# A change to a kernel

A Trainium2 kernel in raw Bass. Each change is traced through the code before it is run; then its result is given, and at the end why.

## The inputs

From the reference program:

~~~python
kernel_name = 'mk_gnn_preln_d4_gnn_r8_87c4cf'
~~~

The reference program's inputs, by name, type and shape:

~~~text
x: float32 [6250, 128]
src: int32 [206250]
dst: int32 [206250]
edge_attr_128: float32 [206250, 128]
edge_attr_2: float32 [206250, 2]
edge_weight: float32 [206250]
L1_gnn_mW1: float32 [258, 128]
L1_gnn_mb1: float32 [128]
L1_gnn_mW2: float32 [128, 128]
L1_gnn_mb2: float32 [128]
L1_gnn_uW1: float32 [256, 128]
L1_gnn_ub1: float32 [128]
L1_gnn_uW2: float32 [128, 128]
L1_gnn_ub2: float32 [128]
L1_gnn_gamma: float32 [128]
L1_gnn_beta: float32 [128]
L2_gnn_weight: float32 [128, 128]
L2_gnn_bias: float32 [128]
L3_gnn_W1: float32 [3, 128, 128]
L3_gnn_b1: float32 [3, 128]
L3_gnn_g1: float32 [3, 128]
L3_gnn_be1: float32 [3, 128]
L3_gnn_W2: float32 [3, 128, 128]
L3_gnn_b2: float32 [3, 128]
L3_gnn_g2: float32 [3, 128]
L3_gnn_be2: float32 [3, 128]
~~~

## The kernel

This version passes the check below. Parts that the changes do not touch are left out, as marked.

~~~python
from contextlib import ExitStack
import concourse.bass as bass
from concourse import mybir
FP32 = mybir.dt.float32
I32 = mybir.dt.int32
ALU = mybir.AluOpType
ACT = mybir.ActivationFunctionType
ENG = mybir.EngineType
NODES = 6250
EDGES = 206250
F = 128
P = 128
BLOCKS = -(-NODES // P)
LAST = NODES - (BLOCKS - 1) * P
TILES = -(-EDGES // P)
TAIL = EDGES - (TILES - 1) * P
SG = -(-(TILES + BLOCKS - 1) // P)
TROWS = SG * P
STEPS = TROWS
U = 16
QUAD = 4
QUADS = U // QUAD
AHEAD = 2 * QUAD
BODIES = STEPS // U
SLOTS = 8
PARTS = 3
KA = 2 * PARTS * PARTS
STAGED = 1 + 4 * BODIES
# ... lines 29 to 36 left out
WPB = P // WN
# ... lines 38 to 49 left out
NP = BLOCKS * P
# ... lines 51 to 57 left out
QN = STEPS // QUAD
SHARE = EDGES // NODES + 1
MARGIN = 10
DONE = [min(-(-(SHARE * b + SHARE + MARGIN) // QUAD), QN) for b in range(BLOCKS)]
# ... lines 62 to 65 left out
POSITIONS = QN + LAG["support"] + 4
EWN = 6
def group_schedule():
    groups = [(c, d) for c in range(EARLY_CHUNKS) for d in range(BLOCKS)]
    ready = [DONE[(c + 1) * CHUNK - 1] + LAG["support"] + 1 for c in range(EARLY_CHUNKS)]
    at, k = [], 0
    for m in range(QN):
        for u in ((1, 3) if m % 2 == 0 or k >= (EARLY_CHUNKS - 2) * BLOCKS else (2,)):
            if k < len(groups) and m >= ready[groups[k][0]]:
                at.append(m * QUAD + u)
                k += 1
    at += [STEPS + v for v in range(len(groups) - k)]
    return groups, at
# ... lines 79 to 85 left out
def position_of(step):
    return step // QUAD if step < STEPS else QN + (step - STEPS) // 2
def steps_of(m):
    if m < QN:
        return list(range(m * QUAD, (m + 1) * QUAD))
    return [step for step in (STEPS + (m - QN) * 2, STEPS + (m - QN) * 2 + 1) if step < STEPS + EXTRA]
# ... lines 92 to 107 left out
assert WCH * WGC == WG and BODIES * U == STEPS and CHUNKS * CHUNK + 1 == BLOCKS and CHUNKS % 2 == 0 and TROWS >= TILES
def build_gnn(nc, x, rec, dst_rows, ends, sup_ends, attr128, attr2, mW1, mb1, mW2, mb2, uW1, ub1, uW2, ub2, gamma, beta,
              W2g, bias2g, L3W1T, L3b1, L3g1, L3be1, L3W2T, L3b2, L3g2, L3be2, out):
    ctx = ExitStack()
    with ctx:
        def sb(name, shape, dt=FP32):
            return ctx.enter_context(nc.sbuf_tensor(name, shape, dt))
        def sem(name):
            return ctx.enter_context(nc.semaphore(name))
        flag_tab = nc.dram_tensor("flag_tab", (1, 1), I32).ap()
        weight_mat = nc.dram_tensor("weight_mat", (BLOCKS, P, NP), FP32).ap()
        count_mat = nc.dram_tensor("count_mat", (BLOCKS, P, NP), BF16).ap()
        step_tab = nc.dram_tensor("step_tab", (2, AHEAD + TROWS), I32).ap()
        body_tab = nc.dram_tensor("body_tab", (2, BODIES + 1, 32), I32).ap()
        blk_row, start_row = body_tab[0], body_tab[1]
# ... lines 123 to 126 left out
        X = sb("X", [P, BLOCKS, F])
        H = sb("H", [P, BLOCKS, F])
        ACC = sb("ACC", [P, BLOCKS, 2 * F + 1])
        T1 = sb("T1", [P, BLOCKS, F])
        BIG = sb("BIG", [P, 2 * NP])
        HT = BIG[:, 0:NP]
        T2 = BIG[:, NP:2 * NP]
        def of_big(at, n):
            return BIG[:, at:at + n], at + n
        G_, at = of_big(0, U * F)
        HE_, at = of_big(at, U * (2 * F + 1))
        DT_, at = of_big(at, 2 * QUAD * P)
        D_, at = of_big(at, U * P)
        RELB_, at = of_big(at, U * P // 2)
        A18_, at = of_big(at, U * P // 2)
        assert at == 11280
        G = G_.rearrange("p (s f) -> p s f", f=F)
        HE = HE_.rearrange("p (s f) -> p s f", f=2 * F + 1)
        DT = DT_.rearrange("p (s f) -> p s f", f=QUAD * P)
# ... lines 146 to 151 stand in the diff
        WT = REL_WT[:, TROWS:2 * TROWS]
        IDX = sb("IDX", [P, QUADS, QUAD], I32)
        T1f = T1[:, :, :].rearrange("p b f -> p (b f)")
        ACCf = ACC[:, :, :].rearrange("p b f -> p (b f)")
        LO = T1f[:, 0:WINDOWS // 2].bitcast(BF16)
        CODE = T1f[:, WINDOWS // 2:WINDOWS].bitcast(BF16)
        WW = BIG[:, 2 * NP - WINDOWS:2 * NP]
        TD = ACCf[:, 0:WG * SUP]
        RB = ACCf[:, 0:WG * WN * RUN * 3].rearrange("p (g j c r) -> p g j c r", j=WN, c=RUN, r=3)
        TJ = BIG[:, 0:WGC * SUPS].rearrange("p (k c) -> p k c", c=SUPS)
        DLBI = BIG[:, WGC * SUPS:(WGC + 1) * SUPS].bitcast(I32)
        DLB = BIG[:, (WGC + 1) * SUPS:(WGC + 2) * SUPS]
        LOF = BIG[:, 0:WG * P].rearrange("p (g j c) -> p g j c", j=WN, c=HALF)
        CODEF = BIG[:, WG * P:2 * WG * P].rearrange("p (g j c) -> p g j c", j=WN, c=HALF)
        WF = T1f[:, NP - WG * P:NP].rearrange("p (g j c) -> p g j c", j=WN, c=HALF)
        HOT = (1 + PARTS) * HW * WPAD // 2
        OH1_, at = of_big(NP, HOT)
        WST_, at = of_big(at, 2 * (2 + PARTS) * WPB * 2)
        assert at <= 2 * NP - WINDOWS
# ... lines 171 to 175 left out
        WST = WST_.bitcast(BF16).rearrange("p (a k w j) -> p a k w j", a=2, k=2 + PARTS, w=WPB)
# ... lines 177 to 188 left out
        NODE = sb("NODE", [P, 12, F])
# ... lines 190 to 200 left out
        def early(n, dt=FP32):
            at, taken[0] = taken[0], taken[0] + n
            assert taken[0] <= 12 * F
            return NODEf[:, at:at + n].bitcast(dt) if dt != FP32 else NODEf[:, at:at + n]
        ident = sb("ident", [P, P])
        iota = sb("iota", [P, P])
        iotai = T1[:, 1, :].bitcast(I32)
        ones = sb("ones", [P, P])
        epsc = sb("epsc", [P, 1])
        mW1s = sb("mW1s", [P, 2 * F])
        wc = sb("wc", [P, F])
        w18 = sb("w18", [P, F], BF16)
        wpart = [early(F // 2, BF16) for k in range(PARTS)]
        wmask = sb("wmask", [P, PARTS + 1])
        mW2s = sb("mW2s", [P, F])
        uW1s = sb("uW1s", [P, 2, F])
        uW2s = sb("uW2s", [P, F])
        Wgs = sb("Wgs", [P, F])
        lw1 = sb("lw1", [P, F])
        lw2 = sb("lw2", [P, F])
        bc = {}
        for n in ("mb1", "mb2", "ub2", "gamma", "beta", "bias2g", "g2", "be2"):
            bc[n] = sb("bc_" + n, [P, F])
        ub1c = sb("ub1c", [P, 1])
# ... lines 225 to 228 left out
        g1c = sb("g1c", [P, LAYERS])
        be1c = sb("be1c", [P, LAYERS])
        w2i = early(WG, I32)
        wnode = early(WN * WG).rearrange("p (j g) -> p j g", g=WG)
        tw = early(WG)
        twi = early(WG, I32)
        wstart = early(WN * WG, I32).rearrange("p (j g) -> p j g", g=WG)
        held = early(WN * WG).rearrange("p (j g) -> p j g", g=WG)
        over = early(WG)
        flag = sb("flag", [1, 1], I32)
# ... lines 239 to 245 left out
        dlasti = early(SG, I32)
        dlast = early(SG)
        svec = sb("svec", [P, SG])
        sveci = early(SG, I32)
# ... lines 250 to 253 left out
        tsi = early(SG, I32)
        bsi = early(SG, I32)
        esi = early(SG, I32)
        es2i = early(SG, I32)
        ST = sb("ST", [P, BLOCKS, 6])
        MV = sb("MV", [P, BLOCKS, 2])
        rstd = sb("rstd", [P, BLOCKS])
        nmr = sb("nmr", [P, BLOCKS])
        rcnt = sb("rcnt", [P, BLOCKS])
        cn = sb("cn", [P, BLOCKS])
# ... lines 264 to 274 left out
        step_rows_out, regs_in = sem("step_rows_out"), sem("step_regs_in")
# ... lines 276 to 300 left out
        y_ps, y_normed, y_scaled, yn_ready = sem("y_in_psum"), sem("y_normed"), sem("y_scaled"), sem("y_plus_h_ready")
        h_shifted, gelu_done = sem("h_shifted"), sem("layer_out_ready")
        out_ready, out_stored = sem("out_ready"), sem("out_stored")
        z_sum, y_sum = sem("z_with_bias"), sem("y_with_bias")
        attr_moved, rest_step = sem("attr_sums_moved"), sem("h_rest_step")
        dlb_in = sem("tile_ends_in")
        tw_ready, wstart_ready = sem("window_tile_ready"), sem("window_start_ready")
        chunk_in = [sem(f"window_chunk_then_gathered_rows_in{k}") for k in range(WCH)]
        wcode_ready, wturned, wcopied = sem("window_rows_ready"), sem("window_rows_turned"), sem("window_table_copied")
        td_counted = sem("window_tiles_counted")
        over_ready, over_ps, flag_ready, flag_out = sem("overfull_ready"), sem("overfull_in_psum"), sem("flag_ready"), sem("flag_stored")
        hot_ready, hot_plain = sem("window_onehots_ready"), sem("window_plain_onehots_ready")
        part_staged = sem("block_weight_part_staged")
        group_ps, group_out, count_out = sem("group_in_psum"), sem("group_weights_copied"), sem("group_counts_copied")
        mat_out = [sem(f"matrix_block_stored{k}") for k in range(2)]
        cblk_in = [sem(f"count_block_in{k}") for k in range(3)]
        wsum_ps, wsum_used, csum_ps, osum_ready = sem("dense_sum_ready"), sem("dense_sum_used"), sem("count_sum_ready"), sem("out_sum_ready")
        ws_ready = sem("block_weights_staged")
        csum_part = sem("count_sum_part_added")
        part1, part2, part3 = sem("h_part1_ready"), sem("h_rest1_ready"), sem("h_part2_ready")
# ... lines 321 to 327 stand in the diff
        t_std, xr_used = sem("t_std_ready"), sem("x_row_used")
        xn_aggr, xn_std, xn_norm, newh = sem("new_x_mean_var_ready"), sem("new_x_std_ready"), sem("new_x_scale_ready"), sem("new_h_ready")
        counts_ready, node_step, t_aggr = general_sum, general_hot, general_staged
        means_ready, node_ps, node_free, dsum_ps, dsum_free = s_ready, sT_ps, aT_ps, u_ps, sup_ps
        xrow_in = [agg_ps, o_ps]
        ew_in = general_gathered[0:EWN]
        fw_first_in, fw_in = general_out, [general_gathered[EWN], general_gathered[EWN + 1], general_init]
        gathered, GATHERED0 = chunk_in[0:QUADS], 16 * WGC * (WN + 1)
        attr_in = [sem(f"attr_in{k}") for k in range(QUADS)]
        copied = (hT_sb, p_sb, q_sb, sT_sb, agg_sb, aT_sb, u_sb, o_sb, sup_sb)
        def chunks(eng, body):
            with eng.Fori(0, CHUNKS // 2) as i:
                body(i * 2, CHUNK, 0)
                body(i * 2 + 1, CHUNK, 1)
            body(CHUNKS, 1, 0)
        def chunks_of_pe(body):
            for c in range(C1):
                body(c, CHUNK if c < CHUNKS else 1, c % 2)
        def pipeline(eng, lag, values, position):
            got = values(0, U)
            for q in range(QUADS):
                position(0, q, got, lambda part, q=q: q >= part)
            with eng.Fori(1, BODIES) as i:
                got = values(i, U)
                for q in range(QUADS):
                    position(i, q, got, lambda part: True)
            if lag:
                got = values(BODIES, lag * QUAD)
                for q in range(lag):
                    position(BODIES, q, got, lambda part, q=q: q < part)
        def due(n, name, body):
            b = BLOCK_DONE.get(n - LAG[name])
            if b is not None:
                body(b)
        def wait_alone(eng, signal, value):
            eng.wait_ge(signal, value)
            eng.sem_inc(waits_passed, 1)
        def node_store(eng, dram, array, signal):
            eng.dma_start(dram[0:(BLOCKS - 1) * P, :].rearrange("(b p) f -> p b f", p=P),
                          array[:, 0:BLOCKS - 1, :]).then_inc(signal, 16)
            eng.dma_start(dram[(BLOCKS - 1) * P:NODES, :], array[0:LAST, BLOCKS - 1, :]).then_inc(signal, 16)
# ... lines 369 to 374 stand in the diff
            return array[:, bass.ds(c * CHUNK, nb), :]
        def cols(array, c, nb):
            return array[:, bass.ds(c * CHUNK * P, nb * P)]
        def bank(pair, par, nb):
            return PS[pair + par][:, 0:nb * P]
        def bank3(pair, par, nb):
            return bank(pair, par, nb).rearrange("p (b f) -> p b f", f=F)
        def block_pairs(eng, body):
            with eng.Fori(0, BLOCKS // 2) as i:
                body(i * 2, 0, i)
                body(i * 2 + 1, 1, i)
            body(BLOCKS - 1, 0, BLOCKS // 2)
        def staggered(eng, stages):
            head = -(-max(lag for lag, _ in stages) // 2) + 1
            def apart(b):
                for lag, body in stages:
                    if 0 <= b - lag < BLOCKS:
                        body(b - lag, (b - lag) % 2, (b - lag) // 2)
            for b in range(2 * head):
                apart(b)
            with eng.Fori(head, BLOCKS // 2) as i:
                for u in range(2):
                    for lag, body in stages:
                        body(i * 2 + (u - lag), (u - lag) % 2, i + (u - lag) // 2)
            for b in range(BLOCKS - 1, BLOCKS + max(lag for lag, _ in stages)):
# ... lines 400 to 410 left out
        def counts(start, *order):
            table, n = {}, start
            for t in range(UPDATE_SLOTS):
                for name, lag in order:
                    if 0 <= t - lag < C1:
                        n += 1
                        table[name, t - lag] = n
            return table
        def slot(t, lag, body):
            c = t - lag
# ... lines 421 to 436 left out
        def flag_of(engine, eng):
            eng.wait_ge(flag_out, 16)
            return nc.values_load(flag_tab[0:1, 0:1], engines=[engine], min_val=0, max_val=P * (WN * WG + BLOCKS))
# ... lines 440 to 448 left out
        block = ctx.enter_context(nc.Block())
        @block.sync
        def _(sp):
# ... lines 452 to 454 left out
            sp.wait_ge(acc_ready, 1)
            sp.dma_start(X[0:LAST, BLOCKS - 1, :], x[(BLOCKS - 1) * P:NODES, :]).then_inc(x_in, 16)
            for to, of in ((mW1s[:, 0:F], mW1[0:F, :]), (mW1s[:, F:2 * F], mW1[F:2 * F, :]),
                           *((wc[j * 6 + c * 3:j * 6 + c * 3 + 3, :], mW1[2 * F + c:2 * F + c + 1, :].broadcast_to([3, F])) for j in range(PARTS) for c in range(2)),
                           (mW2s[:, :], mW2), (uW1s[:, 0, :], uW1[0:F, :]), (uW1s[:, 1, :], uW1[F:2 * F, :]), (uW2s[:, :], uW2),
                           (Wgs[:, :], W2g), (bc["mb1"][:, :], mb1.partition_broadcast(P)), (bc["mb2"][:, :], mb2.partition_broadcast(P)),
                           (bc["ub2"][:, :], ub2.partition_broadcast(P)), (bc["gamma"][:, :], gamma.partition_broadcast(P)),
                           (bc["beta"][:, :], beta.partition_broadcast(P)), (bc["bias2g"][:, :], bias2g.partition_broadcast(P)),
                           (ub1c[:, :], ub1.rearrange("(f a) -> f a", a=1))):
                if to.tensor is wc:
                    sp.wait_ge(a18_clear, 1)
                sp.dma_start(to, of).then_inc(weights_in, 16)
            sp.wait_ge(consts, 7)
            sp.dma_start(step_tab[:, 0:AHEAD], iotai[0:2, 0:AHEAD]).then_inc(step_rows_out, 16)
            sp.wait_ge(steps_ready, 1)
            sp.dma_start(step_tab[0, AHEAD:].rearrange("(g p) -> p g", p=P), bsi[:, :], allow_slow_non_contiguous=True).then_inc(step_rows_out, 16)
            sp.dma_start(step_tab[1, AHEAD:].rearrange("(g p) -> p g", p=P), esi[:, :], allow_slow_non_contiguous=True).then_inc(step_rows_out, 16)
            sp.wait_ge(step_rows_out, 48)
            for k in range(2):
# ... lines 474 to 479 stand in the diff
            sp.dma_start(flag_tab, flag[:, :]).then_inc(flag_out, 16)
            overfull = flag_of(ENG.SP, sp)
            def store_block(b, par, i):
                sp.wait_ge(group_out, (b + 1) * GROUPS + BANKS)
                sp.dma_start(weight_mat[b, :, :], WB[par]).then_inc(mat_out[par], 16)
                sp.dma_start(count_mat[b, :, :], CB[par]).then_inc(mat_out[par], 16)
            def store_blocks():
                block_pairs(sp, store_block)
                sp.wait_ge(mat_out[0], 32 * 25)
                sp.wait_ge(mat_out[1], 32 * 24)
            def load_counts():
                def load(l, b, k):
                    sp.dma_start(CIN[k], count_mat[b, :, :]).then_inc(cblk_in[k], 16)
                sp.wait_ge(fin_ps, FIN0 + BLOCKS)
                load(0, 1, 1)
                for l in range(LAYERS):
                    if l:
                        sp.wait_ge(csum_ps, l * BLOCKS)
                        load(l, 2, 0)
                        sp.wait_ge(csum_ps, l * BLOCKS + 2)
                        load(l, 3, 1)
                    with sp.Fori(2 if l else 1, BLOCKS // 2) as i:
                        for par in range(2):
                            sp.wait_ge(csum_ps, l * BLOCKS + (i * 2 + par - 1))
                            load(l, i * 2 + par, par)
                    sp.wait_ge(csum_ps, l * BLOCKS + BLOCKS - 2)
                    load(l, BLOCKS - 1, 0)
                    if l + 1 < LAYERS:
                        if l == 0:
                            sp.wait_ge(attr_moved, C1)
                            sp.wait_ge(parts_ready, C1)
                        load(l + 1, 0, 2)
                        sp.wait_ge(csum_ps, l * BLOCKS + BLOCKS - 1)
                        load(l + 1, 1, 1)
            def general_table(array, signal, count):
                wait_alone(sp, signal, count)
                node_store(sp, tables[0], array, general_out)
# ... lines 517 to 523 stand in the diff
                sp.wait_ge(p_sb, hi + 1)
# ... lines 525 to 531 stand in the diff
                for u in range(q * QUAD, (q + 1) * QUAD):
                    sp.dma_start(HE[:, u, F:2 * F], attr128[bass.ds(first[u], P), :]).then_inc(attr_in[q], 16)
            def edge_window(k):
                c, d = GROUPS_OF[k]
                if k >= EWN:
                    sp.wait_ge(sum_ready, GROUP_STEP[k - EWN] + 1)
                sp.dma_start(EW[k % EWN], weight_mat[d, :, c * CHUNK * P:(c + 1) * CHUNK * P]).then_inc(ew_in[k % EWN], 16)
            def x_row(b):
                if b >= 2:
                    sp.wait_ge(xr_used, b - 1)
                sp.dma_start(X_ROW[b % 2], x_tab[b * P:(b + 1) * P, :]).then_inc(xrow_in[b % 2], 16)
            def final_window(w):
                slot = w if w < FW_FIRST else FW_FIRST + (w - FW_FIRST) % 3
                n = min(2, BLOCKS - 2 * w)
                sp.dma_start(FW[slot][:, 0:n * FSRC * P].rearrange("p (d s) -> p d s", d=n),
                             weight_mat[2 * w:2 * w + n, :, LAST_SRC * P:NP].rearrange("d p s -> p d s")).then_inc(
                    fw_first_in if w < FW_FIRST else fw_in[slot - FW_FIRST], 16)
            def edge_loads():
                sp.wait_ge(table_out, TABLE_PIECES * 16)
                sp.wait_ge(x_stored_in, STORED)
                first = None
# ... lines 553 to 559 stand in the diff
                        edge_window(k)
                    due(n, "x_row", x_row)
                sp.wait_ge(sum_ready, STEPS)
                for w in range(FW_FIRST + 1):
                    final_window(w)
                sp.wait_ge(sum_ready, STEPS + EXTRA)
                final_window(FW_FIRST + 1)
                sp.wait_ge(node_free, ALL_NODE_USES)
                sp.wait_ge(xr_used, BLOCKS)
                final_window(FW_FIRST + 2)
                for w in range(FW_FIRST + 3, FWINS):
                    if w == FWINS - 5:
                        sp.dma_start(CIN[0], count_mat[0, :, :]).then_inc(cblk_in[0], 16)
                    sp.wait_ge(fin_ps, FIN0 + 2 * (w - 3) + 2)
                    final_window(w)
            def general_loads():
                with sp.Fori(0, BODIES) as i:
                    first = registers(ENG.SP, start_row, i, EDGES - P)
                    for q in range(0, QUADS, 2):
                        attr_rows(i, q, first)
# ... lines 580 to 601 left out
        @block.gpsimd
        def _(pool):
# ... lines 604 to 615 left out
            for j in range(WCH):
                pool.wait_ge(tw_ready, j + 1)
                for g in chunk_of(j):
                    pool.indirect_dma_start(TD[:, g * SUP:(g + 1) * SUP].bitcast(I32), None, dst_rows, bass.IndirectOffsetOnAxis(ap=twi[:, g:g + 1], axis=0)
                                            ).then_inc(chunk_in[j], 16)
            pool.wait_ge(steps_ready, 1)
            for g in range(SG):
                pool.indirect_dma_start(RS[:, g, :, :].rearrange("p c r -> p (c r)").bitcast(I32), None, rec.rearrange("t c r -> t (c r)"),
# ... lines 624 to 628 left out
            for j in range(WN):
                for k in range(WCH):
                    pool.wait_ge(wstart_ready, j * WCH + k + 1)
                    for g in chunk_of(k):
                        pool.indirect_dma_start(RB[:, g, j, :, :].rearrange("p c r -> p (c r)").bitcast(I32), None, rec.rearrange("t c r -> (t c) r"),
# ... lines 634 to 637 left out
            def staged_block(b, par, i):
                at = bass.ds(b * WPB, WPB)
                over4 = lambda flat: flat.rearrange("p (w a) -> p w a", a=1).broadcast_to([P, WPB, 4])
                first = lambda k: WST[:, par, k, :, 0]
                wait_alone(pool, hot_ready, (b + 1) * HOTS)
                pool.tensor_copy(WST[:, par, 0, :, :], over4(LO[:, at]))
                pool.tensor_copy(WST[:, par, 1, :, :], over4(CODE[:, at]))
                pool.tensor_copy(WST[:, par, 2, :, :], over4(WW[:, at])).then_inc(part_staged, 1)
                wait_alone(pool, part_staged, b * 5 + 1)
                pool.tensor_tensor(WS[:, 0, :], WW[:, at], first(2), ALU.subtract).then_inc(part_staged, 1)
# ... lines 648 to 650 left out
                pool.tensor_tensor(WS[:, 1, :], WS[:, 0, :], first(3), ALU.subtract).then_inc(part_staged, 1)
# ... lines 652 to 655 left out
            def staged_blocks():
                block_pairs(pool, staged_block)
                pool.wait_ge(wsum_ps, BLOCKS + 2)
# ... lines 659 to 662 left out
            def gathers(table, at, staged, slots, done):
                stage(0, 0, staged)
                with pool.Fori(0, BODIES) as i:
                    for q in range(QUADS):
                        stage(i * U + (q + 1) * QUAD, (q + 1) % QUADS, staged)
                        pool.wait_ge(staged, at * STAGED + (i * 4 + q + 1))
                        wait_alone(pool, slots, at * STEPS + (i * U + (q + 1) * QUAD))
# ... lines 670 to 673 left out
                wait_alone(pool, staged, (at + 1) * STAGED)
            def general(at):
                wait_alone(pool, general_out, (at + 1) * 32)
                gathers(tables[0], at, general_staged, general_slots, general_gathered)
            overfull = flag_of(ENG.Pool, pool)
# ... lines 679 to 684 left out
            def edge_gathers():
                for n in range(QN):
                    quad_gathers(n // QUADS, n % QUADS)
                wait_alone(pool, staged, QN)
# ... lines 689 to 691 left out
            def general_edges():
                with pool.Fori(0, BODIES) as i:
                    for q in range(QUADS):
                        quad_gathers(i, q)
                wait_alone(pool, staged, QN)
# ... lines 697 to 720 left out
            def next_parts():
                pool.wait_ge(fin_ps, FIN0 + BLOCKS)
# ... lines 723 to 746 left out
        @block.scalar
        def _(act):
# ... lines 749 to 795 left out
            act.sem_inc(wsum_used, 2)
            def group_copies(b, par, i):
                act.wait_ge(mat_out[par], i * 32)
                act.wait_ge(wsum_ps, b + 1)
# ... lines 800 to 811 left out
            overfull = flag_of(ENG.Activation, act)
# ... lines 813 to 831 left out
                act.dma_start(A18[0:KA, q, :].rearrange("k (u e) -> k u e", e=P),
                              at_tab[bass.ds(step, QUAD), :, :].rearrange("u k e -> k u e")).then_inc(a18_in[q], 16)
            def attr_rows(i, q):
                first = registers(ENG.Activation, start_row, i, EDGES - P, -q * QUAD, QUAD)
                act.wait_ge(slots_free, i * U + (q + 1) * QUAD)
                for u in range(QUAD):
                    act.dma_start(HE[:, q * QUAD + u, F:2 * F], attr128[bass.ds(first[u], P), :]).then_inc(attr_in[q], 16)
            def act_quad(i, q, more):
                act.wait_ge(rows_added, i * QUADS + (q + 1))
                if more:
                    stage(i * U + (q + QUADS) * QUAD, q)
                hidden = HE[:, q * QUAD:(q + 1) * QUAD, 0:F]
                act.activation(hidden, hidden, ACT.Relu).then_inc(relu_done, 1)
                if q % 2 == 0:
                    attr_rows(i, q + 1)
                if more:
                    load_quad(i * U + (q + QUADS) * QUAD, q)
            act.wait_ge(idx_free, 1)
            for q in range(QUADS):
                stage(q * QUAD, q)
# ... lines 852 to 858 stand in the diff
                def body(c, nb):
                    own = slice(c * CHUNK, c * CHUNK + nb)
                    act.wait_ge(aggr_done, aggregated(c))
                    act.activation(rstd[:, own], MV[:, own, 1], ACT.Sqrt, bias=epsc[:, 0:1]).then_inc(std_ready, 1)
                return body
            def h_turned(c, nb):
                act.wait_ge(hT_ps, HT_PS["old", c])
                act.activation(cols(HT, c, nb), PS[0][:, 0:nb * P], ACT.Copy).then_inc(hT_sb, 1)
            def s_turned(c, nb):
                act.wait_ge(sT_ps, c + 1)
                act.activation(cols(T2, c, nb), PS[1][:, 0:nb * P], ACT.Copy).then_inc(sT_sb, 1)
            def agg_turned(c, nb):
                act.wait_ge(aT_ps, c + 1)
                act.activation(cols(T2, c, nb), PS[3][:, 0:nb * P], ACT.Copy).then_inc(aT_sb, 1)
            def upd_hidden(c, nb):
                act.wait_ge(u_ps, c + 1)
                act.activation(cols(T2, c, nb), PS[4][:, 0:nb * P], ACT.Relu, bias=ub1c[:, 0:1]).then_inc(u_sb, 1)
            def t_normed(c, nb):
                act.wait_ge(norm_ready, NORM["t", c])
                for b in range(c * CHUNK, c * CHUNK + nb):
# ... lines 879 to 888 left out
            def general_way():
                with act.Fori(0, BODIES - 1) as i:
                    for q in range(QUADS):
                        act_quad(i, q, True)
                for q in range(QUADS):
                    act_quad(BODIES - 1, q, False)
# ... lines 895 to 955 left out
            def edge_way():
                for n in range(POSITIONS):
                    if n < QN:
                        act_quad(n // QUADS, n % QUADS, n < QN - QUADS)
# ... lines 960 to 971 left out
            for l in range(LAYERS):
                done = lambda v, l=l: l * BLOCKS + (v + 1)
                def turned_sum(v, par, _):
# ... lines 975 to 977 left out
                def gelu_z(v, par, _):
# ... lines 979 to 981 left out
                def std_z(v, par, _):
                    act.wait_ge(z_aggr, done(v))
                    act.activation(rstd[:, par:par + 1], MV[:, par, 1:2], ACT.Sqrt, bias=epsc[:, 0:1]).then_inc(z_std, 1)
                def std_y(v, par, _):
                    act.wait_ge(y_aggr, done(v))
                    act.activation(rstd[:, 2 + par:3 + par], MV[:, 2 + par, 1:2], ACT.Sqrt, bias=epsc[:, 0:1]).then_inc(y_std, 1)
                def layer_out(v, par, _):
# ... lines 989 to 991 left out
        @block.tensor
        def _(pe):
# ... lines 994 to 1033 left out
            def block_products(b, par):
                lead, share = 2, 7
                def some(q):
                    if q == lead:
                        pe.wait_ge(group_out, (b + 1) * GROUPS + BANKS)
                        pe.wait_ge(wsum_used, b + 1)
                    if q >= lead:
                        for h in range((q - lead) * share // 2, (q - lead + 1) * share // 2):
                            mm = pe.matmul(PS[6 + par][:, 0:F], WB[par][:, h * P:(h + 1) * P], H[:, h, :], start=(h == 0), stop=(h == BLOCKS - 1))
                        if q == GROUPS - 1:
                            mm.then_inc(wsum_ps, 1)
# ... lines 1045 to 1054 left out
            overfull = flag_of(ENG.PE, pe)
            def step_sums(at):
                with pe.Fori(0, BODIES) as i:
                    for u in range(U):
                        pe.wait_ge(general_gathered[u % SLOTS], (at * BODIES + i) * 32 + 16 * (u // SLOTS + 1))
                        pe.wait_ge(general_hot, at * STEPS + (i * U + u + 1))
# ... lines 1061 to 1081 left out
            pe.sem_inc(wsum_ps, 2)
            pe.wait_ge(h_ready, C1)
            two_ways(pe, overfull, built_blocks, lambda: step_sums(0))
            def turn_h(c, nb, par):
                pe.wait_ge(h_ready, C1 + 1 + c)
                pe.wait_ge(hT_sb, c)
                for j in range(nb):
                    mm = pe.transpose(PS[par][:, j * P:(j + 1) * P], H[:, c * CHUNK + j, :], ident[:, :])
                mm.then_inc(hT_ps, 1)
            def pq(c, nb, par):
                pe.wait_ge(hT_sb, c + 2)
                pe.wait_ge(p_sb, c)
                pe.wait_ge(q_sb, c)
                for j in range(nb):
                    lhs = HT[:, bass.ds((c * CHUNK + j) * P, P)]
                    pe.matmul(PS[2 + par][:, j * P:(j + 1) * P], lhs, mW1s[:, 0:F], start=True, stop=True)
                    mm = pe.matmul(PS[4 + par][:, j * P:(j + 1) * P], lhs, mW1s[:, F:2 * F], start=True, stop=True)
                mm.then_inc(p_ps, 1)
            for c, nb, par in sizes():
                turn_h(c, nb, par)
# ... lines 1102 to 1108 stand in the diff
                pe.wait_ge(a18_in[q], (i + 1) * 16)
                if again_:
                    pe.wait_ge(rows_added, i * QUADS + (q - 1))
                for u in range(QUAD):
                    to = PS[q % 2][:, u * F:(u + 1) * F]
                    pe.matmul(to, DT[:, q % 2, u * P:(u + 1) * P], T1[:, b[q * QUAD + u], :], start=True, stop=False)
                    mm = pe.matmul(to, A18[:, q, u * P:(u + 1) * P], w18[:, :], start=False, stop=True)
                mm.then_inc(pre_ps, 1)
            def hidden_ready(i, q):
                pe.wait_ge(relu_done, i * QUADS + (q + 1))
                pe.wait_ge(onehot_ready, i * QUADS + (q + 1))
                pe.wait_ge(attr_in[q % QUADS], (i + q // QUADS + 1) * 16 * QUAD)
            def edge_sum(step, k, u):
                pe.wait_ge(slots_free, step + (1 + U - QUAD))
                return pe.matmul(PS[4 + u][:, 0:2 * F + 1], D[k * QUAD + u], HE[:, k * QUAD + u, :], start=True, stop=True)
            def pe_quad(i, q, b, on):
                if on(0):
                    edge_rows(i, q, b, on(2))
                if on(1):
                    hidden_ready(i, q - 1)
# ... lines 1129 to 1177 left out
            def general_way():
                pipeline(pe, 1, lambda i, n: registers(ENG.PE, blk_row, i, BLOCKS - 1, 0, n) if n == U else None, pe_quad)
# ... lines 1180 to 1224 left out
                    mm = pe.matmul(PS[4 + u][:, 3 * F:4 * F], EW[k % EWN][:, j * P:(j + 1) * P], T1[:, c * CHUNK + j, :], start=(j == 0), stop=(j == CHUNK - 1))
                return mm
            def final_products():
                pe.wait_ge(node_free, ALL_NODE_USES)
                for d in range(BLOCKS):
                    c, w = d // CHUNK, d // 2
                    slot_ = w if w < FW_FIRST else FW_FIRST + (w - FW_FIRST) % 3
                    if d == 0:
                        pe.wait_ge(fw_first_in, 16 * FW_FIRST)
                    if d % 2 == 0 and w >= FW_FIRST:
                        pe.wait_ge(fw_in[slot_ - FW_FIRST], 16 * ((w - FW_FIRST) // 3 + 1))
                    if d % CHUNK == 0 and c >= 2:
                        pe.wait_ge(fin_free, FIN0 + c - 1)
                    for j in range(FSRC):
                        mm = pe.matmul(PS[c % 2][:, d % CHUNK * F:(d % CHUNK + 1) * F], FW[slot_][:, (d % 2 * FSRC + j) * P:(d % 2 * FSRC + j + 1) * P],
                                       T1[:, LAST_SRC + j, :], start=(j == 0), stop=(j == FSRC - 1))
                    mm.then_inc(fin_ps, 1)
            def edge_way():
                got = None
# ... lines 1244 to 1250 stand in the diff
                    due(n, "new_turned", turned_new_h)
                    due(n, "out", block_out)
                    due(n, "hidden", block_hidden)
                    due(n, "agg_turned", turned_agg)
                    due(n, "agg", block_agg)
                    due(n, "turned", turned_rows)
                    if 1 <= n <= QN:
                        hidden_ready(i, q - 1)
                    if n >= 1:
                        for step in steps_of(n - 1):
                            if step < STEPS:
                                mm = edge_sum(step, (n - 1) % QUADS, step % QUAD)
                            else:
                                pe.wait_ge(slots_free, step + (1 + U - QUAD))
                            if step in GROUP_AT:
                                mm = weight_group(GROUP_AT[step], step % QUAD)
                            mm.then_inc(sum_ready, 1)
                final_products()
            two_ways(pe, overfull, edge_way, general_way)
# ... lines 1270 to 1290 left out
            def node_products(l, b):
                for lag, body in stages(l):
                    if 0 <= b - lag < BLOCKS:
                        body(b - lag, (b - lag) % 2)
            def count_products(l, par, k, first, last):
                for h in range(first, last):
# ... lines 1297 to 1304 left out
            def first_layer_start():
                pe.wait_ge(cblk_in[0], 16)
                pe.wait_ge(fin_free, FIN0 + C1)
# ... lines 1308 to 1312 left out
            def next_layer_start(l):
# ... lines 1314 to 1316 left out
                for n, (first, last) in enumerate(((0, 15), (15, 30), (30, lead))):
                    pe.wait_ge(parts_ready, known + last)
                    count_products(l, 1, 1, first, last)
# ... lines 1320 to 1329 left out
            def dense_layers():
                for l in range(LAYERS):
# ... lines 1332 to 1338 left out
                    with pe.Fori(3, BLOCKS // 2) as i:
                        for par in range(2):
                            products(l, i * 2 + par, par, i + 1)
                            for lag, body in stages(l):
                                body(i * 2 + (par - lag), (par - lag) % 2)
# ... lines 1344 to 1347 left out
            def general_layers():
                for l in range(LAYERS):
                    step_sums(l + 2)
                    staggered(pe, tuple((lag, lambda v, par, _, body=body: body(v, par)) for lag, body in stages(l)))
            pe.wait_ge(layer_in, LAYERS * 128)
            two_ways(pe, overfull, dense_layers, general_layers)
        @block.vector
        def _(dve):
# ... lines 1356 to 1417 left out
            dve.tensor_scalar(es[:, :], ts[:, :], float(P), float(EDGES - P), ALU.mult, ALU.min)
# ... lines 1419 to 1425 left out
            for k in range(WCH):
                dve.wait_ge(chunk_in[k], 16 * WGC)
                for n in range(WGC):
                    g = k * WGC + n
                    tile = TD[:, g * SUP:(g + 1) * SUP]
                    last = dve.tensor_scalar(tile, tile.bitcast(I32), wnode[:, 0, g:g + 1], None, ALU.is_lt, ALU.add, accum_out=over[:, g:g + 1])
# ... lines 1432 to 1438 left out
            for g in range(SG):
                dve.wait_ge(rows_gathered, 16 * SG)
                dve.tensor_copy(SRCF[:, g, :], RS[:, g, :, 0].bitcast(I32)).then_inc(rel_ready, 1)
                dve.tensor_scalar(RELF[:, g, :], RS[:, g, :, 1].bitcast(I32), b128[:, g:g + 1], None, ALU.subtract).then_inc(rel_ready, 1)
# ... lines 1443 to 1453 left out
            def held_edges(j, k):
                dve.wait_ge(chunk_in[k], 16 * WGC * (j + 2))
                for g in range(k * WGC, (k + 1) * WGC):
                    own = RB[:, g, j, :, 1]
                    last = dve.tensor_scalar(own, own.bitcast(I32), wnode[:, j, g:g + 1], None, ALU.is_equal, ALU.add, accum_out=held[:, j, g:g + 1])
# ... lines 1459 to 1476 left out
            for j in range(WN):
                for k in range(WCH):
# ... lines 1479 to 1481 left out
                    number = RB[:, part, j, 0:HALF, 0].bitcast(I32)
                    low, code = LOF[:, part, j, :], CODEF[:, part, j, :]
                    dve.tensor_scalar(low.bitcast(I32), number, P - 1, None, ALU.bitwise_and)
                    link(dve.tensor_scalar(code.bitcast(I32), number, 7, 1, ALU.logical_shift_right, ALU.logical_shift_left))
                    dve.tensor_copy(low, low.bitcast(I32))
                    dve.tensor_copy(WF[:, part, j, :], RB[:, part, j, 0:HALF, 2])
                    last = dve.scalar_tensor_tensor(code, code.bitcast(I32), float(j + 1), RB[:, part, j, 0:HALF, 1], ALU.add, ALU.mult)
# ... lines 1489 to 1503 left out
            def added(b, par):
                dve.wait_ge(wsum_ps, b + 3)
                dve.tensor_tensor(X[:, b, :], X[:, b, :], PS[6 + par][:, 0:F], ALU.add).then_inc(wsum_used, 1)
            def block_statistics(b):
                wait_alone(dve, wsum_used, b + 3)
# ... lines 1509 to 1538 left out
            overfull = flag_of(ENG.DVE, dve)
# ... lines 1540 to 1543 left out
            def accumulate(i, u, at, to, width, sums, slots):
                dve.wait_ge(sums, at * STEPS + (i * U + u + 1))
                dve.wait_ge(slots, at * STEPS + (i * U + u + SLOTS))
                dve.tensor_tensor(to, to, PS[4 + u % 4][:, 0:width], ALU.add).then_inc(slots, 1)
            def pass_sums(at, array, weighted):
                with dve.Fori(0, BODIES) as i:
                    b = registers(ENG.DVE, blk_row, i, BLOCKS - 1)
                    for u in range(U + 2):
                        if u < U:
                            onehot(i, u, weighted)
                        if u >= 2:
                            accumulate(i, u - 2, at, array[:, b[u - 2], :], F, general_sum, general_slots)
                wait_alone(dve, general_slots, (at + 1) * STEPS + SLOTS)
# ... lines 1557 to 1598 left out
            def dve_quad(i, q, b, on):
                if on(0):
                    quad_first(i, q, on(1), on(2))
                if on(1):
                    rows_plus(i, q - 1)
                if on(0):
                    quad_onehots(i, q)
                if on(2):
# ... lines 1607 to 1610 left out
            def lagged(i, n):
                return registers(ENG.DVE, blk_row, i, BLOCKS - 1, AHEAD, n)
# ... lines 1613 to 1667 left out
            def general_way():
                pipeline(dve, 2, lagged, dve_quad)
# ... lines 1670 to 1746 left out
            def final_chunks():
                def final_x(c, nb):
                    dve.wait_ge(fin_ps, FIN0 + c * CHUNK + nb)
                    dve.tensor_tensor(blk(X, c, nb), blk(X, c, nb), PS[c % 2][:, 0:nb * F].rearrange("p (b f) -> p b f", f=F), ALU.add).then_inc(fin_free, 1)
                    dve.wait_ge(fin_free, FIN0 + c + 1)
# ... lines 1752 to 1762 left out
                    after(dve.reciprocal(rstd[:, own], rstd[:, own]))
                    dve.scalar_tensor_tensor(nmr[:, own], MV[:, own, 0], -1.0, rstd[:, own], ALU.mult, ALU.mult).then_inc(xn_norm, 1)
                def rest(c, nb):
                    own = slice(c * CHUNK, c * CHUNK + nb)
                    dve.wait_ge(part1, c + 1)
                    dve.tensor_tensor(ACC[:, own, 0:F], blk(H, c, nb), HP[0][:, own, 0, :], ALU.subtract).then_inc(part2, 1)
                def third_part(c, nb):
                    own = slice(c * CHUNK, c * CHUNK + nb)
                    dve.wait_ge(part3, c + 1)
                    dve.tensor_tensor(HP[0][:, own, 2, :], ACC[:, own, 0:F], HP[0][:, own, 1, :], ALU.subtract).then_inc(parts_ready, 1)
                for t in range(C1 + 3):
                    slot(t, 0, final_x)
                    slot(t, 0, final_stats)
                    slot(t, 1, final_scale)
                    slot(t, 2, rest)
                    slot(t, 3, third_part)
            def edge_way():
                dve.wait_ge(x_stored_in, STORED)
                got = None
# ... lines 1782 to 1788 stand in the diff
                        rows_plus(i, q - 1)
                    if n < QN:
                        quad_onehots(i, q)
                    if n >= 2:
                        for step in steps_of(n - 2):
                            edge_step(step, got[q * QUAD + step % QUAD] if step < STEPS else None)
                    due(n, "counted", block_counts)
                    due(n - 1, "agg", block_agg)
                    due(n, "t_aggr", block_t)
                    due(n, "x_new", block_x)
                    due(n, "x_norm", block_scale)
                final_chunks()
            two_ways(dve, overfull, edge_way, general_way)
            def stages(l, out_sum):
                done = lambda v: l * BLOCKS + (v + 1)
                def stats_z(v, par, _):
                    dve.wait_ge(z_ps, done(v))
                    reused(dve, zT_ps, l, v)
                    dve.tensor_tensor(NB_Z[par], PS[4 + par][:, 0:F], L_B1[l], ALU.add).then_inc(z_sum, 1)
# ... lines 1808 to 1811 left out
                def stats_y(v, par, _):
# ... lines 1813 to 1819 left out
                def shift_h(v, par, _):
                    reused(dve, yn_ready, l, v)
                    dve.tensor_tensor(NB_S[par], H[:, v, :], L_BE2[l], ALU.add).then_inc(h_shifted, 1)
                def norm_z(v, par, _):
# ... lines 1824 to 1827 left out
                def norm_y(v, par, _):
# ... lines 1829 to 1838 left out
            def dense_layers():
                dve.wait_ge(attr_moved, C1)
                dve.wait_ge(layer_in, LAYERS * 128)
                for l in range(LAYERS):
                    def out_sum(v, par, _):
# ... lines 1844 to 1852 left out
            def general_layers():
                dve.wait_ge(layer_in, LAYERS * 128)
                dve.wait_ge(h_ready, 4 * C1)
                for l in range(LAYERS):
                    def out_init(c, nb, par):
                        dve.tensor_tensor(blk(T1, c, nb), blk(H, c, nb), ACC[:, bass.ds(c * CHUNK, nb), F:2 * F], ALU.add).then_inc(agg_sb, 1)
                    def general_out_sum(v, par, _):
# ... lines 1860 to 1871 left out
def kernel(**inputs):
# ... lines 1873 to 1884 left out
    flat[0:EDGES, 0], flat[0:EDGES, 1], flat[0:EDGES, 2] = src, dst, np.asarray(inputs["edge_weight"], np.float32).view(np.int32)
    rec[SPECIAL] = flat[EDGES - P:EDGES]
# ... lines 1887 to 1899 left out
~~~

## The check

Each version is built for the chip and then run in the instruction-level simulator with its race detector on. The run must end, and the outputs must be finite and agree with the reference within bounds. A version can fail by a data race, a semaphore race, a deadlock, NaN or inf, wrong values, a read of memory that it has not written, or a refusal by the build. The simulator fills memory that was never written with NaN and refuses most reads of bytes that still belong to an earlier tile. The race detector takes semaphore waits and drains, with what follows from them, as order. Queue order serves between TensorE's matmuls and transposes, except in the row-tile case below; on another engine it does not order a compute instruction's write after an earlier compute instruction's read, whatever the distance. It also counts as data races, when nothing orders them, two engines on one PSUM bank and 32-partition quadrant, reads included; two matmuls from different row tiles of one tiling mode into one bank and quadrant; and two Pool instructions in which different Q7 cores both read or both write the same 16 partitions, the cores being counted from each operand's start partition. A wait on an engine's compute instruction covers its earlier compute instructions. Most reads of SBUF or PSUM bytes last written under another tensor's name are refused, padding included.

## Change 1, to the kernel above

~~~diff
--- before.py
+++ after.py
@@ -146,6 +146,7 @@
         D = [D_[:, k * P:(k + 1) * P] for k in range(U)]
         RELB = RELB_.bitcast(BF16).rearrange("p (q e) -> p q e", e=QUAD * P)
         A18 = A18_.bitcast(BF16).rearrange("p (q e) -> p q e", e=QUAD * P)
+        BODY = sb("BODY", [P, 2, 32], I32)
         SRC = sb("SRC", [P, TROWS + U], mybir.dt.uint16)
         REL_WT = sb("REL_WT", [P, 2 * TROWS])
         REL = REL_WT[:, 0:TROWS]
@@ -321,7 +322,7 @@
         parts_ready = sem("h_parts_ready")
         general_sum, general_slots, general_hot, general_staged, general_init = (
             sem("general_sum_ready"), sem("general_slots_free"), sem("general_onehot_ready"), sem("general_indices_staged"), sem("general_pad"))
-        x_stored_in, fin_ps, fin_free, FIN0, STORED = regs_in, wsum_ps, wsum_used, BLOCKS + 2, 96 + 16
+        x_stored_in, fin_ps, fin_free, FIN0, STORED = regs_in, wsum_ps, wsum_used, BLOCKS + 2, 112 + 16
         general_out = sem("general_table_stored")
         general_gathered = [sem(f"general_gathered{k}") for k in range(SLOTS)]
         rows_added = sem("gathered_rows_added")
@@ -369,6 +370,11 @@
         def registers(engine, row, i, top, lag=0, n=U):
             _, values = nc.values_load_multi_w_load_instructions(
                 row[bass.ds(i, 1), AHEAD - lag:AHEAD - lag + n], engines=[engine], min_val=0, max_val=top,
+                skip_runtime_bounds_check_because="computed on the chip, at most the last block or tile")
+            return values
+        def body_values(engine, k, i, top, lag, n):
+            _, values = nc.values_load_multi_w_load_instructions(
+                BODY[i:i + 1, k, AHEAD - lag:AHEAD - lag + n], engines=[engine], min_val=0, max_val=top,
                 skip_runtime_bounds_check_because="computed on the chip, at most the last block or tile")
             return values
         def blk(array, c, nb):
@@ -474,6 +480,8 @@
                 sp.dma_start(body_tab[k, 0:BODIES, 0:AHEAD], step_tab[k, 0:STEPS].rearrange("(i u) -> i u", u=U)[:, 0:AHEAD]).then_inc(regs_in, 16)
                 sp.dma_start(body_tab[k, 0:BODIES, AHEAD:AHEAD + U], step_tab[k, AHEAD:AHEAD + STEPS].rearrange("(i u) -> i u", u=U)).then_inc(regs_in, 16)
                 sp.dma_start(body_tab[k, BODIES:BODIES + 1, 0:AHEAD], step_tab[k:k + 1, STEPS:STEPS + AHEAD]).then_inc(regs_in, 16)
+            sp.wait_ge(regs_in, 96)
+            sp.dma_start(BODY[0:BODIES + 1, :, :], body_tab.rearrange("k i u -> i k u")).then_inc(regs_in, 16)
             sp.wait_ge(relh_ready, 1)
             sp.dma_start(rel_tab[0, :].rearrange("(g p c) -> p g c", p=P, c=P), RELH).then_inc(rel_out, 16)
             sp.wait_ge(flag_ready, 1)
@@ -517,7 +525,7 @@
             sp.wait_ge(h_ready, C1)
             two_ways(sp, overfull, store_blocks, lambda: general_table(H, h_ready, C1))
             sp.wait_ge(aggr_done, 12)
-            sp.wait_ge(regs_in, 96)
+            sp.wait_ge(regs_in, 112)
             sp.dma_start(x_tab.rearrange("(b p) f -> p b f", p=P), X[:, :, :]).then_inc(x_stored_in, 16)
             pieces = (0, 4, 8, 11, CHUNKS)
             for lo, hi in zip(pieces, pieces[1:]):
@@ -525,7 +533,7 @@
                 sp.dma_start(tables[1][lo * CHUNK * P:hi * CHUNK * P, :].rearrange("(b p) f -> p b f", p=P), T2n[:, lo * CHUNK:hi * CHUNK, :]).then_inc(table_out, 16)
             sp.wait_ge(p_sb, C1 + 1)
             sp.dma_start(tables[1][(BLOCKS - 1) * P:NODES, :], T2n[0:LAST, BLOCKS - 1, :]).then_inc(table_out, 16)
-            sp.wait_ge(regs_in, 96)
+            sp.wait_ge(regs_in, 112)
             sp.wait_ge(acc_ready, 3)
             def attr_rows(i, q, first):
                 sp.wait_ge(slots_free, i * U + (q + 1) * QUAD)
@@ -553,7 +561,7 @@
                 for n in range(POSITIONS):
                     i, q = n // QUADS, n % QUADS
                     if n < QN and q == 0:
-                        first = registers(ENG.SP, start_row, i, EDGES - P)
+                        first = body_values(ENG.SP, 1, i, EDGES - P, 0, U)
                     if n < QN and q % 2 == 0:
                         attr_rows(i, q, first)
                     for k in WINDOW_LOADS.get(n, ()):
@@ -852,7 +860,7 @@
             act.wait_ge(acc_ready, 3)
             act.wait_ge(rel_out, 16)
             act.wait_ge(at_out, 16 * PARTS)
-            act.wait_ge(regs_in, 96)
+            act.wait_ge(regs_in, 112)
             for q in range(QUADS):
                 load_quad(q * QUAD, q)
             def std_of(aggregated):
@@ -1102,7 +1110,7 @@
                 if c:
                     pq(c - 1, CHUNK, 1 - par)
             pq(C1 - 1, 1, (C1 - 1) % 2)
-            pe.wait_ge(regs_in, 96)
+            pe.wait_ge(regs_in, 112)
             pe.wait_ge(q_sb, C1 + 1)
             def edge_rows(i, q, b, again_):
                 pe.wait_ge(dt_ready, i * QUADS + (q + 1))
@@ -1244,7 +1252,7 @@
                 for n in range(POSITIONS):
                     i, q = n // QUADS, n % QUADS
                     if n < QN and q == 0:
-                        got = registers(ENG.PE, blk_row, i, BLOCKS - 1, 0, U)
+                        got = body_values(ENG.PE, 0, i, BLOCKS - 1, 0, U)
                     if n < QN:
                         edge_rows(i, q, got, n >= 2)
                     due(n, "support", block_support)
@@ -1782,7 +1790,7 @@
                 for n in range(POSITIONS):
                     i, q = n // QUADS, n % QUADS
                     if n < QN + 2 and q == 0:
-                        got = lagged(i, U if n < QN else 2 * QUAD)
+                        got = body_values(ENG.DVE, 0, i, BLOCKS - 1, AHEAD, U if n < QN else 2 * QUAD)
                     if n < QN:
                         quad_first(i, q, n >= 1, n >= 2)
                     if 1 <= n <= QN:
~~~

### Trace

1. Hunks in order.
- `BODY = sb("BODY", [P, 2, 32], I32)`: new SBUF tensor, 256 bytes per partition.
- `STORED` goes from 96+16 to 112+16 on `x_stored_in`, which is `regs_in`.
- New helper `body_values` loads registers from `BODY[i:i+1, k, ...]`.
- SP: a wait on `regs_in` 96, then a DMA `body_tab` -> `BODY[0:BODIES + 1]`, adding 16.
- SP before the `x_tab` store, and SP before `attr_rows`: wait 96 becomes 112.
- SP `edge_loads`: `first` comes from `BODY`, k=1, lag 0, n=16.
- ACT and PE: wait 96 becomes 112.
- PE `edge_way`: `got` from `BODY`, k=0, lag 0.
- DVE `edge_way`: `got` from `BODY`, k=0, lag 8, n=16 or 8.

2. Sizes. TILES = ceil(206250/128) = 1612, BLOCKS = 49, SG = ceil(1660/128) = 13, TROWS = STEPS = 1664, BODIES = 104, QN = 416. `BODY[0:105]` stays within 128 partitions. The source `body_tab.rearrange("k i u -> i k u")` is [105, 2, 32], the same as the destination. On the SBUF side only dim 0 steps partitions; k and u step inside the row, as the Trainium skill's DMA page requires. 105 partitions do not divide by 16, so the transfer uses fewer engines, but the semaphore still reaches its full 16.

3. Count on `regs_in`. Each k issues three DMAs of 16: columns 0:8, columns 8:24 and the last row 0:8. Two k give 96. SP waits for 96 with nothing else outstanding on that semaphore, so no later increment can fill the count. BODY then brings 112. SP waits for 112 before `sp.dma_start(x_tab...).then_inc(x_stored_in, 16)`, which brings 128 = STORED. Would a wait for 112 be met by the `x_tab` increment instead? That DMA is issued only after SP has seen 112, so no mix is possible. Any unseen wait left at 96 would still cover the six table DMAs.

4. Deadlock by the new early wait? The six DMAs are already issued when SP waits, and each needs only `step_rows_out` 48, waited on earlier. Nothing later on SP is needed for them. The wait ends, and `rel_tab` and `flag_tab` follow, only later in time.

5. Order of the BODY write with its readers. PE: `pe.wait_ge(regs_in, 112)` stands before the edge loop. SP: `sp.wait_ge(x_stored_in, STORED)` stands at the start of `edge_loads`, and 128 includes 112. DVE: `dve.wait_ge(x_stored_in, STORED)` stands at the start of `edge_way`. Nothing printed writes BODY again, and it shares bytes with no view. The full-count wait means that the data has landed. No race is found.

6. Which words are read?
- SP: n=0, i=0, columns 8:24; middle n=208, i=52; last n=412, i=103. Columns 8:24 are written for rows 0 to 103.
- PE: the same columns and rows, k=0.
- DVE: lag 8 gives columns 0:16 for i=0..103. At n=416, i=104, n < QN is false, so columns 0:8 are read, which is exactly what the last-row DMA writes. n < QN+2 with q==0 ends there.
Column 8+u holds `step_tab[AHEAD + i*16 + u]`, as the former `blk_row` and `start_row` loads had. For k=0, `blk_row` is `body_tab[0]`; for k=1, `start_row` is `body_tab[1]`. The helper keeps the slice `AHEAD - lag:AHEAD - lag + n`, so values agree with the old loads.

7. Unwritten words. Does the new DMA touch some? Yes. `body_tab` has 32 columns and only 0:24 are written; row 104 has only 0:8. The DMA copies all 32 columns, so columns 24:32 of every row, and 8:32 of row 104, are never-written DRAM. The memory fill is NaN; the copied type is I32, which has no NaN value, and the copy does no arithmetic. Step 6 shows that none of these words reaches a register or an output. What remains is whether the check objects to the copy itself, as a read of memory that was never written. The printed lines do not settle that, and the risk stays open.

8. Space, in bytes per partition.
- X, H and T1: 3 × 25088 = 75264. ACC: 49×257×4 = 50372. BIG: 50176. Sum 175812.
- SRC 3360, REL_WT 13312, IDX 64, NODE 6144: 198692.
- ident, iota and ones 1536: 200228. mW1s 1024, wc 512, w18 256, mW2s 512, uW1s 1024, uW2s, Wgs, lw1 and lw2 2048: 205604.
- Eight `bc` rows 4096: 209700.
- ub1c, epsc, wmask, flag 28; g1c and be1c about 24; svec 52; ST 1176; MV 392; rstd, nmr, rcnt and cn 784: about 212156.
- BODY 256: about 212412.
The skill gives 224 - 16 = 208 KiB = 212992. About 580 bytes are left. If small tensors are rounded up to 32 bytes, some 320 bytes more go and about 250 remain. Some allocations may stand in lines left out (225 to 228, for one), so this total is a floor. It fits by the printed lines, narrowly.

9. Operand legality. `BODY[i:i+1, ...]` starts at any partition 0 to 104. The load fills registers on the sequencer and is no lane operation, so the quadrant start of compute operands is not in question here; the Trainium skill does not give a start rule for such a load. `i` in the three edge loops is a Python int (`n // QUADS`), so the slice is static. The general way keeps `registers` with `bass.ds` on DRAM and a loop variable, and still finds `body_tab` written.

10. Race on `body_tab`. The BODY DMA reads it after 96, and later DRAM loads only read it too. No writer follows. PSUM use and the engine loops are otherwise unchanged, and faster loads only shift timing under the existing waits.

11. Weighing. No race, semaphore mix, deadlock or wrong value follows from the printed lines. Two risks remain: the copy of unwritten DRAM padding (step 7) and the thin space margin (step 8). The riskiest new access is the load from BODY at DVE i=104, closed by the row written with `body_tab[k, BODIES:BODIES + 1, 0:AHEAD]` and by the wait for STORED. The forecast is a pass with clear doubt; a read of unwritten memory would be the first failure, a refusal for space the second.

Verdict before the run: it passes the check (chance of passing: 52 in 100).

### Result

The version read memory that it had not written, or went out of bounds.

~~~text
RuntimeError: Attempt to read data for DRAM tensor body_tab accessed memory that's partially uninitialized
~~~

## Trying a fix

Step 7 found it: `BODY[0:BODIES + 1, :, :]` copies all 32 columns of `body_tab`, of which 24:32 in each row and 8:32 in row 104 were never written. The message's "partially uninitialized" DRAM tensor `body_tab` is that source.

~~~diff
--- before.py
+++ after.py
@@ -323,5 +323,5 @@
         general_sum, general_slots, general_hot, general_staged, general_init = (
             sem("general_sum_ready"), sem("general_slots_free"), sem("general_onehot_ready"), sem("general_indices_staged"), sem("general_pad"))
-        x_stored_in, fin_ps, fin_free, FIN0, STORED = regs_in, wsum_ps, wsum_used, BLOCKS + 2, 112 + 16
+        x_stored_in, fin_ps, fin_free, FIN0, STORED = regs_in, wsum_ps, wsum_used, BLOCKS + 2, 128 + 16
         general_out = sem("general_table_stored")
         general_gathered = [sem(f"general_gathered{k}") for k in range(SLOTS)]
@@ -482,5 +482,6 @@
                 sp.dma_start(body_tab[k, BODIES:BODIES + 1, 0:AHEAD], step_tab[k:k + 1, STEPS:STEPS + AHEAD]).then_inc(regs_in, 16)
             sp.wait_ge(regs_in, 96)
-            sp.dma_start(BODY[0:BODIES + 1, :, :], body_tab.rearrange("k i u -> i k u")).then_inc(regs_in, 16)
+            sp.dma_start(BODY[0:BODIES, :, 0:AHEAD + U], body_tab[:, 0:BODIES, 0:AHEAD + U].rearrange("k i u -> i k u")).then_inc(regs_in, 16)
+            sp.dma_start(BODY[BODIES:BODIES + 1, :, 0:AHEAD], body_tab[:, BODIES:BODIES + 1, 0:AHEAD].rearrange("k i u -> i k u")).then_inc(regs_in, 16)
             sp.wait_ge(relh_ready, 1)
             sp.dma_start(rel_tab[0, :].rearrange("(g p c) -> p g c", p=P, c=P), RELH).then_inc(rel_out, 16)
@@ -526,5 +527,5 @@
             two_ways(sp, overfull, store_blocks, lambda: general_table(H, h_ready, C1))
             sp.wait_ge(aggr_done, 12)
-            sp.wait_ge(regs_in, 112)
+            sp.wait_ge(regs_in, 128)
             sp.dma_start(x_tab.rearrange("(b p) f -> p b f", p=P), X[:, :, :]).then_inc(x_stored_in, 16)
             pieces = (0, 4, 8, 11, CHUNKS)
@@ -534,5 +535,5 @@
             sp.wait_ge(p_sb, C1 + 1)
             sp.dma_start(tables[1][(BLOCKS - 1) * P:NODES, :], T2n[0:LAST, BLOCKS - 1, :]).then_inc(table_out, 16)
-            sp.wait_ge(regs_in, 112)
+            sp.wait_ge(regs_in, 128)
             sp.wait_ge(acc_ready, 3)
             def attr_rows(i, q, first):
@@ -861,5 +862,5 @@
             act.wait_ge(rel_out, 16)
             act.wait_ge(at_out, 16 * PARTS)
-            act.wait_ge(regs_in, 112)
+            act.wait_ge(regs_in, 128)
             for q in range(QUADS):
                 load_quad(q * QUAD, q)
@@ -1111,5 +1112,5 @@
                     pq(c - 1, CHUNK, 1 - par)
             pq(C1 - 1, 1, (C1 - 1) % 2)
-            pe.wait_ge(regs_in, 112)
+            pe.wait_ge(regs_in, 128)
             pe.wait_ge(q_sb, C1 + 1)
             def edge_rows(i, q, b, again_):
~~~

The two copies read only written words: columns 0:24 of rows 0 to 103 and 0:8 of row 104, and the edge loops load nothing else from `BODY`. The second copy raises the count to 128, so every printed wait for 112 becomes 128 and `STORED` becomes 144. Space is unchanged. The remaining risk is a later fault, such as register loads from `BODY`, that the stopped run never reached. Chance of passing: 83 in 100.

The patched version passed the check.

The pass confirms that the two sliced copies, the count of 128 and `STORED` at 144 hold together in the simulator; the patched version was not run on a chip. The patch cures the fault, since the unwritten words are no longer read. It keeps `BODY` and all its readers and gives up only the single copy: the second DMA makes the larger count necessary. The raised waits were not tested one by one.

## Why change 1 failed

The rule comes from the stated check and the run: a `dma_start` that reads unwritten bytes fails at the read, even inside a copy of padding. The wait for `regs_in` 96 orders the copy after all six writers, so time is not the problem. They write 2 × (104 × 24 + 8) = 5008 of 2 × 105 × 32 = 6720 words, which leaves 1712 unwritten.

Before the change, `registers` loaded slices straight from the DRAM rows: at most columns 0:24 of rows 0 to 103, and for the last row only columns 0:8. No printed load touched the padding.

By the code a chip would not be harmed. The padding lies inside the tensor, and no printed load from `BODY` takes those words into a register, so there the patch would change no output: it removes a read that the check forbids. That is not run.

The trace in hindsight. Step 7 reached the exact words, then weakened the finding with "the copied type is I32, which has no NaN value, and the copy does no arithmetic". That argument answers whether NaN would spread. It does not answer the separate failure that the check lists, "a read of memory that it has not written". The line "The printed lines do not settle that" was wrong. The shape `(2, BODIES + 1, 32)`, the three writers' slices and the unsliced source settle it together with that sentence of the check. Step 11 then forecast a pass over a read certain on every schedule. It also named the load at DVE i=104 as the riskiest new access, though that load reads only written words and the copy of step 7 is the access that failed.

Step 6 is right about what the engines load, but it proves only that values are correct, not that the copy is allowed. The waits in steps 3 to 5 count correctly. The second risk, the narrow space of step 8, did not come about: the patched version keeps the same `BODY` tensor and was built.

To carry over. When a change adds a read of a tensor, such as a whole copy of a padded DRAM table where earlier code read only slices, compare the range read with the union of the writers' slices; this checker objects to unwritten words at the copy, whether or not they are used later.
